# A change to a kernel

A Trainium2 kernel in raw Bass. Each change is traced through the code before it is run; then its result is given, and at the end why.

## The inputs

The reference program's inputs, by name, type and shape:

~~~text
x: float32 [6250, 256]
src: int32 [100000]
dst: int32 [100000]
edge_type_16: int32 [100000]
L0_gnn_relvectors: float32 [16, 256]
L0_gnn_w_ih: float32 [768, 256]
L0_gnn_w_hh: float32 [768, 256]
L0_gnn_b_ih: float32 [768]
L0_gnn_b_hh: float32 [768]
L0_ffn_sW1: float32 [256, 256]
L0_ffn_sb1: float32 [256]
L0_ffn_sW2: float32 [256, 128]
L0_ffn_sb2: float32 [128]
L0_ffn_sW3: float32 [128, 256]
L0_ffn_sb3: float32 [256]
L0_ffn_eW1: float32 [4, 256, 128]
L0_ffn_eb1: float32 [4, 128]
L0_ffn_eW2: float32 [4, 128, 64]
L0_ffn_eb2: float32 [4, 64]
L0_ffn_eW3: float32 [4, 64, 256]
L0_ffn_eb3: float32 [4, 256]
L0_ffn_gW: float32 [256, 4]
L0_ffn_gb: float32 [4]
L1_gnn_W: float32 [256, 256]
L1_gnn_b: float32 [256]
L1_ffn_Wr: float32 [256, 8]
L1_ffn_br: float32 [8]
L1_ffn_ln_g: float32 [8, 256]
L1_ffn_ln_b: float32 [8, 256]
L1_ffn_W1: float32 [8, 256, 1024]
L1_ffn_b1: float32 [8, 1024]
L1_ffn_W2: float32 [8, 1024, 256]
L1_ffn_b2: float32 [8, 256]
~~~

## The kernel

This version passes the check below. Parts that the changes do not touch are left out, as marked.

~~~python
from contextlib import ExitStack
import concourse.bass as bass
from concourse import mybir
F32 = mybir.dt.float32
F16 = mybir.dt.float16
FR = mybir.dt.float32r
I32 = mybir.dt.int32
ALU = mybir.AluOpType
ACT = mybir.ActivationFunctionType
AX = mybir.AxisListType.X
ds = bass.ds
P = 128
N = 6250
D = 256
C = D // P
NE = 100000
RELS = 16
NT = (N + P - 1) // P
NPAD = NT * P
GW = 4
GROUPS = NT // GW
SIZES = [1] + [GW] * (GROUPS - 1) + [GW // 2] * 2
LAST = len(SIZES) - 1
W = GW * P
EP, EJ = 112, 7
CHUNKS = EP * EJ
U = 4
M = 8
MH = 8
LANDED = 4
BLOCKS = CHUNKS // U
PASS = -(-(BLOCKS + M) // M) * M
SPAN = 1024
KCOLS = (1 + PASS) * U
PARTS = 2
ROW = PARTS * D
TYPES = 32
SCALE = 2048.0
BIG = float(1 << 20)
EPS = 1e-5
H = 1024
HC = H // P
E0 = 4
G_HIGH, G_ONE, G_LOW, G_AGAIN, G_ROWS = 0, 4, 5, 9, 14
E1 = 8
TT = 256
SUB = TT // P
CAP = NPAD + TT
ECOLS = CAP // P
LCOLS = E1 * ECOLS + SUB
NROW = D + E1
TILES_MIN = 3
TURN_CREDIT = 3
CREDIT = 1
LOOP = "the loop's bounds and the edge windows keep it inside"
def program(nc, a, out):
    assert NT == GROUPS * GW + 1 and EP * EJ * P >= NE and BLOCKS % LANDED == 0 and BLOCKS % 2 == 0 and M == MH and PASS % M == 0
    def narrow(value, low, high):
        return nc.s_assert_within(value, low, high, skip_runtime_bounds_check_because=LOOP)
    with ExitStack() as ctx:
        def sem(name):
            return ctx.enter_context(nc.semaphore(name))
        def sb(name, shape, dt, where=None):
            return (where or ctx).enter_context(nc.sbuf_tensor(name, shape, dt))
        bank = [ctx.enter_context(nc.psum_tensor(f"bank{i}", [P, 512], F32)) for i in range(8)]
        free_after = nc.dram_tensor("free_after", (NT, PASS), I32).ap()
        table1 = nc.dram_tensor("table1", (NPAD, PARTS * D), F16).ap()
        table2 = nc.dram_tensor("table2", (NPAD, PARTS * D), F16).ap()
        normal = nc.dram_tensor("normal", (NPAD, NROW), F32).ap()
# ... lines 70 to 79 left out
        to_list = sb("to_list", [P, LCOLS], I32)
        from_list = sb("from_list", [P, LCOLS], I32)
        lists = sb("lists", [1, 3 * E1 + 1], I32)
        ts_idx = sb("ts_idx", [P, GW, E1], F32)
        def x_cols(first, count):
            return x_res[:, ds(first * D, count * D)]
# ... lines 86 to 104 left out
        def settled(eng):
            eng.sem_inc(waits_passed, 1)
        def halves(w):
            return [(half, 2 * half, min(2, w - 2 * half)) for half in range((w + 1) // 2)]
        class Chain:
            def __init__(self, eng, name, per):
                self.eng, self.sem, self.per = eng, sem(name), per
            def begin(self, round_):
                base = round_ * self.per
                self.base, self.n = base if isinstance(base, int) else self.eng.snap(base), 0
            def link(self, instruction):
                self.n += 1
                instruction.then_inc(self.sem, 1)
                self.eng.wait_ge(self.sem, self.base + self.n)
            def end(self):
                assert self.n <= self.per, self.n
                if self.n < self.per:
                    self.eng.sem_inc(self.sem, self.per - self.n)
        def size(g):
            return SIZES[g] if isinstance(g, int) else GW
        def first_tile(g):
            return NT - first_window(g) - size(g) if isinstance(g, int) else g * -GW + (NT - 1)
        def slot_of(g, i):
            return size(g) - 1 - i
        def first_window(g):
            return sum(SIZES[:g]) if isinstance(g, int) else g * GW - (GW - 1)
        def ln_stats(dve, chain, var_ready, std_ready, g, w, w0):
            ln_variance(dve, chain, var_ready, w, w0, stats, mean_var)
            ln_rstd_(dve, chain, std_ready, g, w, stdev, rstd)
        def ln_variance(dve, chain, var_ready, w, w0, stats_, mean_var_):
            settled(dve)
            for i in range(w):
                last = nc.vector.bn_stats(stats_[:, i, :], x_cols(w0 + i, 1))
            chain.link(last)
            settled(dve)
            for i in range(w):
                last = nc.vector.bn_aggr(mean_var_[:, i, :], stats_[:, i, :])
            last.then_inc(var_ready, 1)
        def ln_rstd_(dve, chain, std_ready, g, w, stdev_, rstd_):
            dve.wait_ge(std_ready, g + 1)
            chain.link(nc.vector.reciprocal(rstd_[:, 0:w], stdev_[:, 0:w]))
        def ln_apply(w0, w, out_=None, mean_var_=None, rstd_=None):
            out_, mean_var_, rstd_ = out_ or h4, mean_var_ or mean_var, rstd_ or rstd
            for i in range(w):
                last = nc.vector.tensor_scalar(out_[:, i, :], x_cols(w0 + i, 1), mean_var_[:, i, 0:1],
                                               rstd_[:, i:i + 1], ALU.subtract, ALU.mult)
            return last
        def ln_sqrt(act, var_ready, std_ready, g, w, mean_var_=None, stdev_=None, scaled=False):
            mean_var_, stdev_ = mean_var_ or mean_var, stdev_ or stdev
            act.wait_ge(var_ready, g + 1)
            nc.scalar.activation(stdev_[:, 0:w], mean_var_[:, 0:w, 1], ACT.Sqrt, bias=(eps_scaled if scaled else eps)[:, 0:1],
                                 scale=1.0 / SCALE ** 2 if scaled else 1.0).then_inc(std_ready, 1)
# ... lines 157 to 162 left out
        def layer_buffers(n, where):
            return (sb(f"rows{n}", [P, M * U, ROW], F16, where),
                    sb(f"onehot{n}", [P, MH * U, P], F16, where), sb(f"spare{n}", [P, 1], F32, where),
                    sb(f"stats{n}", [P, GW, 6], F32, where), sb(f"mean_var{n}", [P, GW, 2], F32, where),
                    sb(f"stdev{n}", [P, GW], F32, where), sb(f"rstd{n}", [P, GW], F32, where))
# ... lines 168 to 171 left out
        def wt(name, shape):
            weights[name] = sb(name, shape, F32, layer0)
            return weights[name]
        def split_wt(name, shape):
            return tuple(sb(f"{name}_{half}", shape, FR, layer0) for half in ("high", "low"))
# ... lines 177 to 207 left out
        mirror = sb("mirror", [P, EP], F32, setup)
        coli = sb("coli", [64, 4], I32, setup)
        tables = sb("tables", [1, 8, NT], F32, setup)
        seen_i = sb("seen_i", [1, NT], I32, setup)
        on_pass = sb("on_pass", [64, 2, NT], F32, setup)
        hot_words = onehot[:, :, :].rearrange("p s d -> p (s d)").bitcast(F32)
        upto, upto_i, base_i, free_i = (hot_words[:, k * PASS:(k + 1) * PASS] for k in range(4))
        upto_i, base_i, free_i = (v.bitcast(I32) for v in (upto_i, base_i, free_i))
        at_block = hot_words[:, 4 * PASS:6 * PASS].rearrange("p (k d) -> p k d", d=PASS)
        ring_words = rows[:, :, :].rearrange("p s d -> p (s d)").bitcast(F32)
# ... lines 218 to 226 left out
        def table1_groups(eng, stages):
            with eng.Fori(0, GROUPS // 2) as pair:
                both = [stages(pair * 2 + turn_, GW, turns[turn_]) for turn_ in range(2)]
                for steps in zip(*both):
                    for step in steps:
                        step()
            for step in stages(GROUPS, 1, turns[0]):
                step()
        assert GROUPS % 2 == 0
        edges_clear = sem("edges_clear")
# ... lines 237 to 257 left out
        EDGE_LOADS = 9
        with nc.Block() as block:
            @block.sync
            def _(sp):
# ... lines 262 to 279 left out
                def store(g, w, buffers):
                    part_ = buffers[5]
                    sp.wait_ge(s_lo, TURN_CREDIT + 2 * g + (2 if w > 1 else 1))
                    sp.dma_start(table1[ds(g * W, w * P), :].rearrange("(t p) d -> p t d", p=P),
                                 part_[:, 0:w, :]).then_inc(s_out, 16)
                    sp.wait_ge(s_out, 16 * g + 16)
                    sp.sem_inc(s_left, 1)
                table1_groups(sp, lambda g, w, buffers: [lambda: store(g, w, buffers)])
                sp.wait_ge(free_stored, 16)
            @block.gpsimd
# ... lines 290 to 318 left out
            def _(act):
                n = 0
                def load(dst, src):
                    nonlocal n
                    n += 1
                    act.dma_start(dst, src, allow_slow_non_contiguous=True).then_inc(loads_done, 16)
# ... lines 325 to 346 left out
                load(b_l2[:, 1:3], a["L0_ffn_eb2"].rearrange("(q r) k -> (r k) q", r=2))
                for at in (G_HIGH, G_LOW, G_AGAIN):
                    load(b_l3_raw[at:at + E0, :], a["L0_ffn_eb3"])
                for at in (G_ONE, G_AGAIN + E0):
                    load(b_l3_raw[at:at + 1, :], a["L0_ffn_sb3"].rearrange("(j p) -> j p", j=1))
                load(gb[:, :], a["L0_ffn_gb"].rearrange("(j p) -> j p", j=1).to_broadcast([P, E0]))
                load(br[:, :], a["L1_ffn_br"].rearrange("(j p) -> j p", j=1).to_broadcast([P, E1]))
                weights["loads"] = n
                def stages(g, w, buffers):
                    _, mean_var_, stdev_, _, h4_, part_ = buffers
                    def high():
                        for half, lo, k in halves(w):
                            act.wait_ge(s_h, g + 1)
                            act.wait_ge(s_left, g + CREDIT)
                            nc.scalar.activation(part_[:, lo:lo + k, 0:D], h4_[:, lo:lo + k, :],
                                                 ACT.Copy).then_inc(s_hi, 1)
                    return [lambda: ln_sqrt(act, s_var, s_std, g, w, mean_var_, stdev_, True), high]
                act.wait_ge(consts_ready, 4)
                act.sem_inc(s_lo, TURN_CREDIT)
# ... lines 366 to 381 left out
            def _(dve):
# ... lines 383 to 439 left out
                def scan(values, other, op):
                    step = 1
                    while step < NT:
                        nc.vector.tensor_copy(other[:, 0:step], values[:, 0:step])
                        chain.link(nc.vector.tensor_tensor(other[:, step:NT], values[:, step:NT],
                                                           values[:, 0:NT - step], op))
                        values, other, step = other, values, step * 2
                    return values
                nc.vector.tensor_copy(upto[:, :], upto_i[:, :])
# ... lines 449 to 496 left out
                def columns(first):
                    return ident[0:G_ROWS, first:first + E0].unsqueeze(2).to_broadcast([G_ROWS, E0, 64])
# ... lines 499 to 507 left out
                    def variance():
                        variance_chain.begin(g)
                        ln_variance(dve, variance_chain, s_var, w, g * GW, stats_, mean_var_)
                    def normalise():
                        rstd_chain.begin(g)
                        ln_rstd_(dve, rstd_chain, s_std, g, w, stdev_, rstd_)
                        nc.vector.tensor_copy(ln_mean[:, ds(g * GW, w)], mean_var_[:, 0:w, 0])
                        nc.vector.tensor_scalar(ln_rstd[:, ds(g * GW, w)], rstd_[:, 0:w], 1.0 / SCALE, None, ALU.mult)
                        dve.wait_ge(s_hi, TURN_CREDIT + 2 * g - 2)
                        ln_apply(g * GW, w, h4_, mean_var_, rstd_).then_inc(s_h, 1)
                    def first_rest():
                        dve.wait_ge(s_h, g + 1)
                        for half, lo, k in halves(w):
                            dve.wait_ge(s_hi, TURN_CREDIT + 2 * g + half + 1)
                            nc.vector.tensor_tensor(part_[:, lo:lo + k, D:2 * D], h4_[:, lo:lo + k, :],
                                                    part_[:, lo:lo + k, 0:D], ALU.subtract).then_inc(s_lo, 1)
# ... lines 524 to 599 left out
            def __init__(self, name, table, with_types):
                self.table, self.with_types = table, with_types
                self.landed = [sem(f"{name}_rows_landed{m}") for m in range(LANDED)]
                self.rows_ready = sem(name + "_rows_ready")
                self.frees = sem(name + "_frees")
                self.used = sem(name + "_used")
                self.hot = sem(name + "_onehot_ready")
                self.done = sem(name + "_window_done")
                self.evacuated = sem(name + "_window_evacuated")
        def window_first(eng, t):
            return eng.value_load(windows[0:1, ds(t, 1)], min_val=0, max_val=NT * PASS)
        def ring(eng, n, blocks):
            return narrow(eng.snap((n % blocks) * U), 0, (blocks - 1) * U)
        def pool_chunks(pool, q, run):
            count = pool.value_load(passes[0:1, 0:1], min_val=1, max_val=NT)
            with pool.Fori(0, count) as p:
                pool.dma_start(frees[:, :], free_after[ds(p, 1), :]).then_inc(q.frees, 16)
                pool.wait_ge(q.frees, p * 16 + 16)
                settled(pool)
                def ready(i, blocks):
                    pool.wait_ge(q.landed[i % LANDED],
                                 p * (BLOCKS // LANDED * 16 * U) + (i // LANDED + 1) * (16 * U))
                    pool.sem_inc(q.rows_ready, blocks)
                def free(i):
                    pool.wait_ge(q.used, pool.value_load(frees[0:1, i:i + 1], min_val=1, max_val=NT * (PASS + 1) + MH))
                    settled(pool)
                free(0)
                for i in range(BLOCKS):
                    for s in range(U):
# ... lines 629 to 631 left out
                        nc.gpsimd.indirect_dma_start(
                            out=rows[:, k % (M * U), 0:ROW], out_offset=None, in_=q.table,
                            in_offset=bass.IndirectOffsetOnAxis(srcT[:, k:k + 1], axis=0)).then_inc(q.landed[i % LANDED], 16)
                    if i + 1 < BLOCKS:
                        free(i + 1)
                    if i % run == run - 1 or i == BLOCKS - 1:
                        ready(i, 1 if i < BLOCKS - 1 else 1 + PASS - BLOCKS)
        def dve_onehots(dve, q, t, late):
            if late:
                blocks = dve.value_load(windows[0:1, ds(t + NT, 1)], min_val=1, max_val=PASS + 1)
                with dve.If(blocks > MH):
                    dve_onehots_of(dve, q, t, MH, blocks)
            else:
                dve_onehots_of(dve, q, t, 0, dve.value_load(early[0:1, ds(t, 1)], min_val=1, max_val=MH))
        def dve_onehots_of(dve, q, t, j0, j1):
            before = dve.snap(window_first(dve, t) + t)
            first = narrow(dve.value_load(windows[0:1, ds(t + 2 * NT, 1)]), 0, PASS)
            base = tbase[:, ds(t, 1)]
            def block_onehots(j):
# ... lines 651 to 665 left out
        def summed(t):
            return bank[5 + t % 2]
        counted = bank[7]
        def pe_window(pe, q, t, acc):
            first = window_first(pe, t)
            blocks = pe.value_load(windows[0:1, ds(t + NT, 1)], min_val=1, max_val=PASS + 1)
            ring_rows, hots = (ring_[:, :, :].rearrange("p s d -> p (s d)") for ring_ in (rows, onehot))
            nc.tensor.matmul(acc[:, 0:ROW], zlhs, zrhs[:, 0:ROW], start=True, stop=False, skip_group_check=True)
# ... lines 674 to 695 left out
        def pe_windows(pe, q, g, i, banks):
            t = first_window(g) + i
            only = isinstance(g, int) and g == 0
            if q.with_types and t >= 2:
                pe.wait_ge(q.evacuated, t - 1)
            if not q.with_types and not (isinstance(t, int) and t < GW):
                pe.wait_ge(q.evacuated, t + 1 - GW)
            if not q.with_types and only:
                i = GW - 1
            pe_window(pe, q, t, summed(t) if q.with_types else banks[i])
        def router_buffers(name, where, experts):
            f = {k: sb(f"{name}_{k}", [P, GW, experts], F32, where) for k in ("lg", "ex", "p", "c", "eq1", "eq2", "p2")}
            f.update({k: sb(f"{name}_{k}", [P, GW], F32, where) for k in ("m", "m1", "m2", "i", "s", "w1", "w2", "e")})
            return f
        def router_logits(f, chain, logits, bias, w, experts):
            lg = f["lg"][:, 0:w, 0:experts]
            chain.link(nc.vector.tensor_tensor(lg, logits.rearrange("p (t e) -> p t e", e=experts),
                                               bias[:, :].unsqueeze(1).to_broadcast([P, w, experts]), ALU.add))
            chain.link(nc.vector.tensor_reduce(f["m"][:, 0:w], lg, AX, ALU.max))
            m = f["m"][:, 0:w].unsqueeze(2).to_broadcast([P, w, experts])
            return nc.vector.tensor_tensor(lg, lg, m, ALU.subtract)
        def router_choice(f, chain, w, experts):
            def wide(v):
                return v[:, 0:w].unsqueeze(2).to_broadcast([P, w, experts])
# ... lines 720 to 748 left out
        S = {n: sem("d_" + n) for n in names}
# ... lines 750 to 752 left out
        def per_half(w):
            return 1 if w > 2 else 2
        def pe_d0(pe, g, w):
            pe.wait_ge(S["h4_ready"], g + 1)
            for c in range(C):
                for i in range(w):
                    last = nc.tensor.transpose(bank[c][:, i * P:(i + 1) * P], h4_in[:, i, c * P:(c + 1) * P], ident[:, :])
            last.then_inc(S["hT_ps"], 1)
        def pe_d1(pe, g, w):
# ... lines 762 to 781 left out
            def products(acc, o, terms, begin, end, waits=()):
                steps = [(w_half, m_half, k) for w_, m_ in terms
                         for w_half, m_half in ((w_[0], m_[0]), (w_[1], m_[0]), (w_[0], m_[1])) for k in range(C)]
                for at, (w_half, m_half, k) in enumerate(steps):
                    for where, name in waits:
                        if where == at:
                            pe.wait_ge(S[name], g + 1)
                    last = nc.tensor.matmul(acc, w_half[:, k, o:o + P], m_half[:, k, 0:n],
                                            start=begin and at == 0, stop=end and at == len(steps) - 1)
                return last
            hidden, inputs = (whhT, (t_high, t_low)), (wihT, (red_high, red_low))
# ... lines 793 to 811 left out
        def pe_d2(pe, g, w):
            n = w * P
            pe.wait_ge(S["hnew"], 2 * g + 2)
            for i in range(w):
                for c in range(C):
                    o = (i % 2) * D + c * P
                    last = nc.tensor.transpose(bank[3 + i // 2][:, o:o + P], nT[:, c, i * P:(i + 1) * P], ident[:, :])
            last.then_inc(S["back_ps"], 1)
        def turn(g, w, b0, b1, ready, done, pe):
            pe.wait_ge(S[ready], g + 1)
            for c, b in enumerate((b0, b1)):
                for i in range(w):
                    last = nc.tensor.transpose(bank[b][:, i * P:(i + 1) * P], h4[:, i, c * P:(c + 1) * P], ident[:, :])
            last.then_inc(S[done], 1)
# ... lines 826 to 865 left out
            def l3(half_of, j, weight, begin, end):
                for half, lo, k in halves(w):
                    for i in range(lo, lo + k):
                        last = nc.tensor.matmul(bank[3 + half][:, (i - lo) * D:(i - lo + 1) * D],
                                                half_of[:, j, i * P:(i + 1) * P], weight, start=begin and i == lo,
                                                stop=end, skip_group_check=True)
                    if end:
                        last.then_inc(S["l3_ps"], per_half(w))
# ... lines 874 to 891 left out
        def act_d0(act, g, w):
            n = w * P
            act.wait_ge(S["hT_ps"], g + 1)
            for c in range(C):
                last = nc.scalar.activation(t_high[:, c, 0:n], bank[c][:, 0:n], ACT.Copy)
            last.then_inc(S["hT_high"], 1)
# ... lines 898 to 921 left out
        def act_d2(act, g, w):
            ln_sqrt(act, S["x1_var"], S["x1_std"], g, w)
        def act_turned(act, g, w, b0, b1, done_ps, done_sb):
            act.wait_ge(S[done_ps], g + 1)
            for c, b in enumerate((b0, b1)):
                last = nc.scalar.activation(t0[:, c, 0:w * P], bank[b][:, 0:w * P], ACT.Copy)
            last.then_inc(S[done_sb], 1)
# ... lines 929 to 959 left out
        def act_d5(act, g, w):
            act.wait_ge(S["table2_out"], 16 * g + 16)
            act.wait_ge(S["h2_ready"], g + 1)
            for half, lo, k in halves(w):
                nc.scalar.activation(part[:, lo:lo + k, 0:D], h4[:, lo:lo + k, :],
                                     ACT.Copy).then_inc(S["hi_done"], per_half(w))
            act.wait_ge(S["lo_done"], CREDIT + 2 * g + 2)
            act.dma_start(table2[ds(first_tile(g) * P, w * P), :].rearrange("(t p) d -> p t d", p=P),
                          part[:, 0:w, :]).then_inc(S["table2_out"], 16)
        def normalised(dve, g, w):
            dve.wait_ge(S["hT_ps"], g)
            for i in range(w):
                t = first_tile(g) + i
                last = nc.vector.tensor_scalar(h4_in[:, i, :], x_cols(t, 1), ln_mean[:, ds(t, 1)], ln_rstd[:, ds(t, 1)],
                                               ALU.subtract, ALU.mult)
            last.then_inc(S["h4_ready"], 1)
        def dve_low(dve, g, w, low, high, b0, b1, high_name, low_name):
            dve.wait_ge(S[high_name], g + 1)
            for c, b in enumerate((b0, b1)):
                last = nc.vector.tensor_tensor(low[:, c, 0:w * P], bank[b][:, 0:w * P], high[:, c, 0:w * P].bitcast(F32),
                                               ALU.subtract)
            last.then_inc(S[low_name], 1)
# ... lines 982 to 1043 left out
            def a2_rest(j):
                dve.wait_ge(S["l2_act"], 6 * g + 4 + j)
                nc.vector.tensor_tensor(a2_low[:, j, 0:w * P], a2T[:, j, 0:w * P], a2_high[:, j, 0:w * P].bitcast(F32),
                                        ALU.subtract).then_inc(S["gated"], 1)
# ... lines 1048 to 1066 left out
        def dve_d5(dve, chain, g, w):
            for half, lo, k in halves(w):
                dve.wait_ge(S["hi_done"], CREDIT + 2 * g + half + 1)
                nc.vector.tensor_tensor(part[:, lo:lo + k, D:2 * D], h4[:, lo:lo + k, :],
                                        part[:, lo:lo + k, 0:D], ALU.subtract).then_inc(S["lo_done"], per_half(w))
        def act_emptied1(act, g, i):
            if i != 2:
                act_empty(act, g, i)
# ... lines 1075 to 1085 left out
        def evacuate1(dve, g, i):
            if i != 2:
                dve_empty(dve, g, i)
        def dve_empty(dve, g, i):
            t = first_window(g) + i
            dve.wait_ge(q1.done, t + 1)
            dve.wait_ge(S["high_out"], t + 1)
            nc.vector.tensor_tensor(red4[:, slot_of(g, i), :], red4[:, slot_of(g, i), :], summed(t)[:, D:ROW],
                                    ALU.add).then_inc(q1.evacuated, 1)
        def nothing(g, w):
            return None
# ... lines 1097 to 1136 left out
        with nc.Block() as block:
            @block.gpsimd
            def _(pool):
                pool_chunks(pool, q1, 2)
            @block.tensor
            def _(pe):
                pe.sem_inc(q1.used, MH)
                run_graph(lambda g, i: pe_windows(pe, q1, g, i, None),
                          [lambda g, w, f=f: f(pe, g, w) for f in (pe_d1, pe_d2, pe_d3, pe_d4)] + [nothing], pe)
            @block.scalar
            def _(act):
                act.sem_inc(S["hi_done"], CREDIT)
                act.sem_inc(S["lo_done"], CREDIT)
                act.dma_start(spare[:, 0:1], zeros[:, 0:1], allow_slow_non_contiguous=True).then_inc(S["table2_out"], 16)
                run_graph(lambda g, i: act_emptied1(act, g, i),
                          [lambda g, w, f=f: f(act, g, w) for f in (act_d1, act_d2, act_d3, act_d4, act_d5)], act)
                act.wait_ge(S["table2_out"], 16 * (LAST + 2))
            @block.vector
            def _(dve):
                chain = Chain(dve, "layer0_chain", 64)
                for at in (G_ONE, G_AGAIN + E0):
                    nc.vector.memset(gate_rows[:, :, at:at + 1].bitcast(F32), 1.0)
                normalised(dve, 0, 1)
                run_graph(dve_gather(dve, q1, evacuate1),
                          [lambda g, w, f=f: f(dve, chain, g, w) for f in (dve_d1, dve_d2, dve_d3, dve_d4, dve_d5)], dve)
        layer0.close()
        ffn = ctx.enter_context(ExitStack())
        W1 = sb("W1", [P, C, H], F32, ffn)
        W2 = sb("W2", [P, HC, D], F32, ffn)
        W1_high, W1_low = ([sb(f"W1_{n}0", [P, C, H], FR, ffn)] for n in ("high", "low"))
        W2_high, W2_low = ([sb(f"W2_{n}0", [P, HC, D], FR, ffn)] for n in ("high", "low"))
        b2 = [sb(f"b2_{b}", [P, D], F32, ffn) for b in range(2)]
        b1 = [sb(f"b1_{b}", [P, HC], F32, ffn) for b in range(2)]
        lng = [sb(f"lng_{b}", [P, 2 * C], F32, ffn) for b in range(2)]
        names = ("raw_loaded small_loaded first_raw_loaded first_small_loaded high_ready weights_ready xs_loaded xs_turned share_taken rows_known xe_high "
                 "xe_ready g1_ps gelu_done hid_high hid_ready y_ps y_ready y_out expert_done out_begun base_loaded base_summed rows_kept").split()
        X = {n: sem("x_" + n) for n in names}
        SMALL = 4
        def expert_loads(b, e):
            raw = ((W1[:, :, :], a["L1_ffn_W1"][ds(e, 1), :, :].rearrange("a (c p) h -> p (a c) h", p=P)),
                   (W2[:, :, :], a["L1_ffn_W2"][ds(e, 1), :, :].rearrange("a (c p) h -> p (a c) h", p=P)))
            small = ((b1[b][:, :], a["L1_ffn_b1"][ds(e, 1), :].rearrange("a (c p) -> p (a c)", p=P)),
                     (b2[b][:, :], a["L1_ffn_b2"][ds(e, 1), :].to_broadcast([P, D])),
                     (lng[b][:, 0:C], a["L1_ffn_ln_g"][ds(e, 1), :].rearrange("a (c p) -> p (a c)", p=P)),
                     (lng[b][:, C:2 * C], a["L1_ffn_ln_b"][ds(e, 1), :].rearrange("a (c p) -> p (a c)", p=P)))
            assert len(small) == SMALL
            return raw, small
        def first_expert(e):
            return "first_" if isinstance(e, int) and e == 0 else ""
        def load_raw(eng, e):
            for dst, src in expert_loads(0, e)[0]:
                eng.dma_start(dst, src, allow_slow_non_contiguous=True).then_inc(X[first_expert(e) + "raw_loaded"], 16)
        def load_small(eng, b, e):
            for dst, src in expert_loads(b, e)[1]:
                eng.dma_start(dst, src, allow_slow_non_contiguous=True).then_inc(X[first_expert(e) + "small_loaded"], 16)
        def small_loaded(eng, e):
            eng.wait_ge(X["first_small_loaded"], 16 * SMALL)
            if not first_expert(e):
                eng.wait_ge(X["small_loaded"], e * (16 * SMALL))
        def act_split(act, b, e):
            act.wait_ge(X[first_expert(e) + "raw_loaded"], e * 32 if not first_expert(e) else 32)
            nc.scalar.activation(W1_high[b][:, :, :], W1[:, :, :], ACT.Copy).then_inc(X["high_ready"], 1)
            nc.scalar.activation(W2_high[b][:, :, :], W2[:, :, :], ACT.Copy).then_inc(X["high_ready"], 1)
        def dve_split_first(dve, b, e):
            dve.wait_ge(X["high_ready"], e * 2 + 1)
            nc.vector.tensor_tensor(W1_low[b][:, :, :], W1[:, :, :], W1_high[b][:, :, :].bitcast(F32),
                                    ALU.subtract).then_inc(X["weights_ready"], 1)
        def dve_split_second(dve, b, e):
            dve.wait_ge(X["high_ready"], e * 2 + 2)
            nc.vector.tensor_tensor(W2_low[b][:, :, :], W2[:, :, :], W2_high[b][:, :, :].bitcast(F32),
                                    ALU.subtract).then_inc(X["weights_ready"], 1)
# ... lines 1208 to 1220 left out
        pos_f = sb("pos_f", [P, GW, 2], F32, layer1)
        pos = sb("pos", [P, 2 * GW], I32, layer1)
        high = sb("high", [P, 2 * GW], I32, layer1)
        high_f = sb("high_f", [P, 2 * GW], F32, layer1)
        low_f = sb("low_f", [P, 2 * GW], F32, layer1)
# ... lines 1226 to 1234 left out
        R = {n: sem("r_" + n) for n in names}
# ... lines 1236 to 1265 left out
        def pe_e2(pe, g, w):
            flat = chosen[:, 0:w, :].rearrange("p t e -> p (t e)")
            pe.wait_ge(R["chosen_ready"], g + 1)
            nc.tensor.matmul(bank[2][:, W // 4:W // 4 + w * E1], ustrict[:, :], flat, start=True, stop=True)
            nc.tensor.matmul(bank[2][:, W // 2:W // 2 + w * E1], ones[:, :], flat, start=True, stop=True).then_inc(R["rank_ps"], 1)
        def pe_e3(pe, g, w):
            first, last_ = isinstance(g, int) and g == 0, isinstance(g, int) and g == LAST
            for k in range(2 * w):
                pe.wait_ge(R["lists_hot"], first_window(g) * 2 + k + 1)
                nc.tensor.matmul(bank[3][:, 0:LCOLS - SUB], lowhot[:, k, :], highhot[:, k, :],
                                 start=first and k == 0, stop=last_ and k == 2 * w - 1,
                                 skip_group_check=True).then_inc(R["listed"], 1)
        def act_e0(act, g, w):
            act.wait_ge(R["sumsT_ps"], g + 1)
            for c in range(C):
                last = nc.scalar.activation(sumsT[:, c, 0:w * P], bank[c][:, 0:w * P], ACT.Copy)
            last.then_inc(R["sumsT_sb"], 1)
            ln_sqrt(act, R["var"], R["std"], g, w)
        def act_e1(act, g, w):
            n = w * P
            act.wait_ge(R["xnT_ps"], g + 1)
            for c in range(C):
                last = nc.scalar.activation(xnT[:, c, 0:n], bank[c][:, 0:n], ACT.Copy)
            last.then_inc(R["xnT_sb"], 1)
            act.wait_ge(R["lg_ready"], g + 1)
            nc.scalar.activation(f1["ex"][:, 0:w, :], f1["lg"][:, 0:w, :], ACT.Exp).then_inc(R["ex_ready"], 1)
        def act_e3(act, g, w):
            act.wait_ge(R["xn_ready"], g + 1)
            act.wait_ge(R["gates_ready"], g + 1)
            act.dma_start(normal[ds(first_tile(g) * P, w * P), :].rearrange("(t p) d -> p t d", p=P),
                          xn[:, 0:w, :]).then_inc(R["xn_out"], 16)
# ... lines 1297 to 1366 left out
        def evacuate2(dve, g, i):
            t = first_window(g) + i
            acc = BANKS2[i] if not (isinstance(t, int) and t == 0) else BANKS2[GW - 1]
            dve.wait_ge(q2.done, t + 1)
            dve.wait_ge(R["high_out"], t + 1)
            nc.vector.tensor_tensor(sums4[:, slot_of(g, i), :], sums4[:, slot_of(g, i), :], acc[:, D:ROW],
                                    ALU.add).then_inc(q2.evacuated, 1)
        def act_high_out(act, g, i):
            t = first_window(g) + i
            acc = BANKS2[i] if not (isinstance(t, int) and t == 0) else BANKS2[GW - 1]
            act.wait_ge(q2.done, t + 1)
            if not (isinstance(g, int) and g == 0):
                act.wait_ge(R["sumsT_ps"], g)
            nc.scalar.activation(sums4[:, slot_of(g, i), :], acc[:, 0:D], ACT.Copy).then_inc(R["high_out"], 1)
        with nc.Block() as block:
# ... lines 1382 to 1393 left out
            def _(pool):
                nc.gpsimd.iota(from_list[:, :], pattern=[[1, LCOLS]], base=0,
                               channel_multiplier=0).then_inc(R["cols_ready"], 1)
                pool_chunks(pool, q2, 3)
            @block.tensor
            def _(pe):
                pe.sem_inc(q2.used, MH)
                steps = [lambda g, w: pe_e0(pe, g, w), lambda g, w: pe_e1(pe, g, w), lambda g, w: pe_e2(pe, g, w), lambda g, w: pe_e3(pe, g, w), nothing]
                run_graph(lambda g, i: pe_windows(pe, q2, g, i, BANKS2), steps, pe)
            @block.scalar
            def _(act):
                act.dma_start(gcn_b[:, :], a["L1_gnn_b"].rearrange("(j p) -> j p", j=1).to_broadcast([P, D]),
                              allow_slow_non_contiguous=True).then_inc(R["gcn_b_loaded"], 16)
                load_raw(act, 0)
                load_small(act, 0, 0)
                act_split(act, 0, 0)
                run_graph(lambda g, i: act_high_out(act, g, i), [lambda g, w: act_e0(act, g, w), lambda g, w: act_e1(act, g, w),
                                              nothing, lambda g, w: act_e3(act, g, w), nothing], act)
                act.wait_ge(R["xn_out"], 16 * (LAST + 1))
            @block.vector
            def _(dve):
# ... lines 1415 to 1420 left out
                dve.wait_ge(R["cols_ready"], 1)
                nc.vector.tensor_copy(iota_cols[:, :], from_list[:, :])
                start.link(nc.vector.tensor_copy(place_f[:, :], place[:, :]))
                dve.sem_inc(R["cols_ready"], 1)
                chain = Chain(dve, "layer1_chain", 64)
                run_graph(dve_gather(dve, q2, evacuate2),
                          [lambda g, w, f=f: f(dve, chain, g, w) for f in (dve_e1, dve_e2, dve_e3)] + [nothing, nothing], dve)
                rows_i, tiles_i = lists[0:1, 0:E1], lists[0:1, E1:2 * E1]
                start.link(nc.vector.tensor_tensor(rows_i, count[0:1, :], region[0:1, :], ALU.subtract))
                start.link(nc.vector.tensor_scalar(tiles_i, rows_i, float(TT - 1), float(TILES_MIN * TT), ALU.add, ALU.max))
                start.link(nc.vector.tensor_single_scalar(tiles_i, tiles_i, TT.bit_length() - 1, ALU.arith_shift_right))
                start.link(nc.vector.memset(lists[0:1, 2 * E1:2 * E1 + 1], 0))
                for e in range(E1):
                    start.link(nc.vector.tensor_tensor(lists[0:1, 2 * E1 + e + 1:2 * E1 + e + 2],
                                                       lists[0:1, 2 * E1 + e:2 * E1 + e + 1],
                                                       lists[0:1, E1 + e:E1 + e + 1], ALU.add))
                listed = bank[3][:, 0:LCOLS - SUB]
                all_, empty = slice(0, LCOLS - SUB), slice(LCOLS - SUB, LCOLS)
                nc.vector.memset(to_list[:, empty], NPAD)
                nc.vector.memset(from_list[:, empty], 0)
                dve.wait_ge(R["listed"], 2 * NT)
                nc.vector.tensor_scalar(past_end[:, all_], listed, 0.0, float(NPAD), ALU.is_equal, ALU.mult)
                start.link(nc.vector.tensor_scalar(from_list[:, all_], listed, 1.0, 0.0, ALU.subtract, ALU.max))
                nc.vector.tensor_tensor(to_list[:, all_], from_list[:, all_], past_end[:, all_], ALU.add)
        layer1.close()
        for halves_, name, shape in ((W1_high, "W1_high1", [P, C, H]), (W1_low, "W1_low1", [P, C, H]),
                                     (W2_high, "W2_high1", [P, HC, D]), (W2_low, "W2_low1", [P, HC, D])):
            halves_.append(sb(name, shape, FR, ffn))
        xs = sb("xs", [P, SUB, NROW], F32, ffn)
        ys = sb("ys", [P, SUB, D], F32, ffn)
        rows_of, rows_before, to_new, to_old = (sb(name, [P, SUB], I32, ffn) for name in
                                                ("rows_of", "rows_before", "to_new", "to_old"))
        base = sb("base", [P, SUB, D], F32, ffn)
        xe = sb("xe", [P, C, TT], F32, ffn)
        xe_high, xe_low = (sb(f"xe_{n}", [P, C, TT], FR, ffn) for n in ("high", "low"))
        hid = sb("hid", [P, HC, TT], F32, ffn)
        hid_high, hid_low = (sb(f"hid_{n}", [P, HC, TT], FR, ffn) for n in ("high", "low"))
        share, share_of_tile = (sb(name, [P, SUB], F32, ffn) for name in ("share", "share_of_tile"))
        PAIRS = HC // 2
        def expert_tiles(eng, body, before_expert=None, beside=(), after_expert=None):
            with eng.Fori(0, E1 // 2) as pair:
                for b in range(2):
                    e = pair * 2 + b
                    if before_expert:
                        before_expert(b, e, pair)
                    tiles = eng.value_load(lists[0:1, ds(e + E1, 1)], min_val=TILES_MIN, max_val=NPAD // TT + 1)
                    first = eng.value_load(lists[0:1, ds(e + 2 * E1, 1)], min_val=0, max_val=E1 * (NPAD // TT + 1))
                    for j, step in enumerate(beside):
                        body(b, e, j, eng.snap(first + j), lambda: step(b, e, pair))
                    with eng.Fori(len(beside), tiles) as j:
                        body(b, e, j, eng.snap(first + j), lambda: None)
                    if after_expert:
                        after_expert(b, e, pair)
        def all_tiles(eng):
            return eng.value_load(lists[0:1, 3 * E1:3 * E1 + 1], min_val=TILES_MIN * E1, max_val=E1 * (NPAD // TT + 1))
        def weights_ready(eng):
            return lambda b, e, pair: eng.wait_ge(X["weights_ready"], e * 2 + 2)
        def expert_ready(eng):
            def ready(b, e, pair):
                eng.wait_ge(X["weights_ready"], e * 2 + 2)
                eng.wait_ge(X["first_small_loaded"], 16 * SMALL)
                eng.wait_ge(X["small_loaded"], e * (16 * SMALL) + CREDIT)
            return ready
        def unless_last(eng, b, pair, step):
            if b == 0:
                step()
            else:
                with eng.If(pair < E1 // 2 - 1):
                    step()
        with nc.Block() as block:
            @block.sync
# ... lines 1492 to 1498 left out
                        settled(sp)
                        def next_small():
                            sp.wait_ge(X["weights_ready"], e * 2 + 4)
                            settled(sp)
                            load_small(sp, 1 - b, narrow(e + 1, 1, E1 - 1))
                        unless_last(sp, b, pair, next_small)
                        with sp.If(pair < E1 // 2 - 1):
                            load_raw(sp, narrow(e + 2, 2, E1 - 1))
            @block.gpsimd
            def _(pool):
                def load(n, at):
                    pool.wait_ge(X["xs_turned"], n + CREDIT)
                    pool.wait_ge(X["share_taken"], n + CREDIT)
                    settled(pool)
                    nc.gpsimd.tensor_copy(rows_of[:, :], from_list[:, at]).then_inc(X["rows_known"], 1)
                    pool.wait_ge(X["rows_known"], n + 1)
                    settled(pool)
                    for s in range(SUB):
                        nc.gpsimd.indirect_dma_start(
                            out=xs[:, s, :], out_offset=None, in_=normal,
                            in_offset=bass.IndirectOffsetOnAxis(rows_of[:, s:s + 1], axis=0)).then_inc(X["xs_loaded"], 16)
                def store(n):
                    for s in range(SUB):
                        pool.wait_ge(X["y_ready"], n * SUB + s + 1)
                        settled(pool)
                        nc.gpsimd.indirect_dma_start(
                            out=out, out_offset=bass.IndirectOffsetOnAxis(to_old[:, s:s + 1], axis=0),
                            in_=ys[:, s, :], in_offset=None, bounds_check=N - 1, oob_is_err=False).then_inc(X["y_out"], 16)
                def load_base(n):
                    pool.wait_ge(X["rows_kept"], n + 1)
                    pool.wait_ge(X["y_out"], n * (16 * SUB) + 16 * SUB)
                    settled(pool)
                    for s in range(SUB):
                        nc.gpsimd.indirect_dma_start(
                            out=base[:, s, :], out_offset=None, in_=out,
                            in_offset=bass.IndirectOffsetOnAxis(rows_before[:, s:s + 1], axis=0),
                            bounds_check=N - 1, oob_is_err=False).then_inc(X["base_loaded"], 16)
                def tile(b, e, j, n, step):
                    at = ds(narrow(pool.snap(e * ECOLS + j * SUB), 0, LCOLS - SUB), SUB)
                    load(n, at)
                    pool.wait_ge(X["out_begun"], 16 * (LAST + 1))
                    settled(pool)
                    store(n)
                    load_base(n)
                expert_tiles(pool, tile)
                n = all_tiles(pool)
                load(n, slice(LCOLS - SUB, LCOLS))
                store(n)
                load_base(n)
                store(n + 1)
                pool.wait_ge(X["y_out"], n * (16 * SUB) + 2 * 16 * SUB)
                pool.wait_ge(X["xs_loaded"], n * (16 * SUB) + 16 * SUB)
            @block.tensor
            def _(pe):
                def turn_tile(n):
                    pe.wait_ge(X["xs_loaded"], n * (16 * SUB) + 16 * SUB)
                    for c in range(C):
                        for s in range(SUB):
                            o = c * TT + s * P
                            last = nc.tensor.transpose(bank[0][:, o:o + P], xs[:, s, c * P:(c + 1) * P],
                                                       ident[:, :])
                    last.then_inc(X["xs_turned"], 1)
                def halves_product(acc, weights_, moving, start, stop):
                    w_high, w_low = weights_
                    m_high, m_low = moving
                    nc.tensor.matmul(acc, w_high, m_high, start=start, stop=False)
                    nc.tensor.matmul(acc, w_high, m_low, start=False, stop=False)
                    return nc.tensor.matmul(acc, w_low, m_high, start=False, stop=stop)
                def tile(b, e, j, n, step):
                    pe.wait_ge(X["xe_ready"], n + 1)
                    for hc in range(HC):
                        if hc % 2 == 0:
                            pe.wait_ge(X["gelu_done"], n * HC + hc + 2)
                        o = (hc % 2) * TT
                        for c in range(C):
                            block_ = slice(hc * P, (hc + 1) * P)
                            last = halves_product(bank[1 + hc // 2][:, o:o + TT],
                                                  (W1_high[b][:, c, block_], W1_low[b][:, c, block_]),
                                                  (xe_high[:, c, :], xe_low[:, c, :]), c == 0, c == C - 1)
                        if hc % 2 == 1:
                            last.then_inc(X["g1_ps"], 1)
                    turn_tile(n + 1)
                    pe.wait_ge(X["y_ready"], n * SUB + 2 * SUB)
                    for hc in range(HC):
                        if hc % 2 == 0:
                            pe.wait_ge(X["hid_ready"], n * PAIRS + hc // 2 + 1)
                        for s in range(SUB):
                            tokens = slice(s * P, (s + 1) * P)
                            last = halves_product(bank[5 + s][:, 0:D], (hid_high[:, hc, tokens], hid_low[:, hc, tokens]),
                                                  (W2_high[b][:, hc, :], W2_low[b][:, hc, :]), hc == 0, hc == HC - 1)
                    last.then_inc(X["y_ps"], 1)
                def expert_end(b, e, pair):
                    nc.tensor.matmul(bank[7][:, 0:P], zeros[:, 0:P], zeros[:, 0:P], start=True,
                                     stop=True).then_inc(X["expert_done"], 1)
# ... lines 1593 to 1597 left out
                turn_tile(0)
                expert_tiles(pe, tile, weights_ready(pe), (), expert_end)
            @block.scalar
            def _(act):
                act.sem_inc(X["gelu_done"], HC)
                def tile(b, e, j, n, step):
                    for pair in range(PAIRS):
                        act.wait_ge(X["g1_ps"], n * PAIRS + pair + 1)
                        for hc in (2 * pair, 2 * pair + 1):
                            o = (hc % 2) * TT
                            nc.scalar.activation(hid[:, hc, :], bank[1 + pair][:, o:o + TT], ACT.Gelu,
                                                 bias=b1[b][:, hc:hc + 1]).then_inc(X["gelu_done"], 1)
                        act.wait_ge(X["gelu_done"], n * HC + HC + 2 * pair + 2)
                        both = slice(2 * pair, 2 * pair + 2)
                        nc.scalar.activation(hid_high[:, both, :], hid[:, both, :], ACT.Copy).then_inc(X["hid_high"], 1)
                    step()
                expert_tiles(act, tile, expert_ready(act), (lambda b, e, pair: unless_last(
                    act, b, pair, lambda: act_split(act, 1 - b, e + 1)),))
            @block.vector
            def _(dve):
                def results_out(n, b):
                    dve.wait_ge(X["base_loaded"], n * (16 * SUB) + 16 * SUB)
                    dve.wait_ge(X["rows_kept"], n + 1)
                    for s in range(SUB):
                        nc.vector.scalar_tensor_tensor(base[:, s, :], b2[b][:, :], share_of_tile[:, s:s + 1], base[:, s, :],
                                                       ALU.mult, ALU.add).then_inc(X["base_summed"], 1)
                    dve.wait_ge(X["y_out"], n * (16 * SUB) + 16 * SUB)
                    nc.vector.tensor_copy(to_old[:, :], to_new[:, :])
                    dve.wait_ge(X["y_ps"], n + 1)
                    dve.wait_ge(X["base_summed"], n * SUB + SUB)
                    for s in range(SUB):
                        nc.vector.scalar_tensor_tensor(ys[:, s, :], bank[5 + s][:, 0:D], share_of_tile[:, s:s + 1],
                                                       base[:, s, :], ALU.mult, ALU.add).then_inc(X["y_ready"], 1)
                def tile(b, e, j, n, step):
                    at = ds(narrow(dve.snap(e * ECOLS + j * SUB), 0, LCOLS - SUB), SUB)
                    dve.wait_ge(X["xs_turned"], CREDIT + n + 1)
                    dve.wait_ge(X["rows_kept"], n + 1)
                    settled(dve)
                    nc.vector.tensor_copy(share[:, :], xs[:, :, ds(e + D, 1)].rearrange("p s a -> p (s a)")).then_inc(X["share_taken"], 1)
                    for c in range(C):
                        last = nc.vector.tensor_scalar(xe[:, c, :], bank[0][:, c * TT:(c + 1) * TT], lng[b][:, c:c + 1],
                                                       lng[b][:, C + c:C + c + 1], ALU.mult, ALU.add)
                    last.then_inc(X["xe_high"], 1)
                    dve.wait_ge(X["xe_high"], 2 * n + 1)
                    nc.vector.tensor_copy(xe_high[:, :, :], xe[:, :, :]).then_inc(X["xe_high"], 1)
                    dve.wait_ge(X["xe_high"], 2 * n + 2)
                    nc.vector.tensor_tensor(xe_low[:, :, :], xe[:, :, :], xe_high[:, :, :].bitcast(F32),
                                            ALU.subtract).then_inc(X["xe_ready"], 1)
                    step()
                    results_out(n, 1 - b if isinstance(j, int) and j == 0 else b)
                    dve.wait_ge(X["y_ready"], n * SUB + 2 * SUB)
                    dve.wait_ge(X["share_taken"], CREDIT + n + 1)
                    settled(dve)
                    nc.vector.tensor_copy(to_new[:, :], to_list[:, at])
                    nc.vector.tensor_copy(share_of_tile[:, :], share[:, :])
                    nc.vector.tensor_copy(rows_before[:, :], from_list[:, at]).then_inc(X["rows_kept"], 1)
                    for pair in range(PAIRS):
                        dve.wait_ge(X["hid_high"], n * PAIRS + pair + 1)
                        both = slice(2 * pair, 2 * pair + 2)
                        nc.vector.tensor_tensor(hid_low[:, both, :], hid[:, both, :], hid_high[:, both, :].bitcast(F32),
                                                ALU.subtract).then_inc(X["hid_ready"], 1)
                dve.sem_inc(X["share_taken"], CREDIT)
                nc.vector.tensor_copy(to_new[:, :], to_list[:, LCOLS - SUB:LCOLS])
                nc.vector.tensor_copy(to_old[:, :], to_list[:, LCOLS - SUB:LCOLS])
                nc.vector.memset(b2[1][:, :], 0.0)
                nc.vector.memset(ys[:, :, :], 0.0).then_inc(X["y_ready"], SUB)
                nc.vector.memset(rows_before[:, :], 0)
                nc.vector.memset(share_of_tile[:, :], 0.0).then_inc(X["rows_kept"], 1)
                def second_rest(rest):
                    return lambda b, e, pair: unless_last(dve, b, pair, lambda: rest(dve, 1 - b, e + 1))
                expert_tiles(dve, tile, expert_ready(dve),
                             (lambda b, e, pair: None, second_rest(dve_split_first), second_rest(dve_split_second)))
                n = all_tiles(dve)
                results_out(n, 1)
        ffn.close()
_INS = ["x", "src", "dst", "edge_type_16", "L0_gnn_relvectors", "L0_gnn_w_ih", "L0_gnn_w_hh", "L0_gnn_b_ih",
        "L0_gnn_b_hh", "L0_ffn_sW1", "L0_ffn_sb1", "L0_ffn_sW2", "L0_ffn_sb2", "L0_ffn_sW3", "L0_ffn_sb3",
        "L0_ffn_eW1", "L0_ffn_eb1", "L0_ffn_eW2", "L0_ffn_eb2", "L0_ffn_eW3", "L0_ffn_eb3", "L0_ffn_gW",
        "L0_ffn_gb", "L1_gnn_W", "L1_gnn_b", "L1_ffn_Wr", "L1_ffn_br", "L1_ffn_ln_g", "L1_ffn_ln_b",
        "L1_ffn_W1", "L1_ffn_b1", "L1_ffn_W2", "L1_ffn_b2"]
def kernel(**inputs):
    import numpy as _np
    import concourse.bacc as _bacc
    from concourse import mybir as _mybir
    from concourse.bass_utils import run_bass_kernel_spmd as _run
    nc = _bacc.Bacc("TRN2", target_bir_lowering=False, num_devices=1)
    arrays, args = {}, {}
    for name in _INS:
        v = _np.ascontiguousarray(inputs[name])
        arrays[f"in_{name}_dram"] = v
        args[name] = nc.dram_tensor(f"in_{name}_dram", v.shape, _mybir.dt.from_np(v.dtype), kind="ExternalInput").ap()
    out = nc.dram_tensor("out_0_dram", (N, D), _mybir.dt.float32, kind="ExternalOutput").ap()
    program(nc, args, out)
    r = _run(nc, [arrays], core_ids=[0])
    return r.results[0]["out_0_dram"]
~~~

## The check

Each version is built for the chip and then run in the instruction-level simulator with its race detector on. The run must end, and the outputs must be finite and agree with the reference within bounds. A version can fail by a data race, a semaphore race, a deadlock, NaN or inf, wrong values, a read of memory that it has not written, or a refusal by the build. The simulator fills memory that was never written with NaN and refuses most reads of bytes that still belong to an earlier tile.

## Change 1, to the kernel above

~~~diff
--- before.py
+++ after.py
@@ -1526,7 +1526,6 @@
                             in_=ys[:, s, :], in_offset=None, bounds_check=N - 1, oob_is_err=False).then_inc(X["y_out"], 16)
                 def load_base(n):
                     pool.wait_ge(X["rows_kept"], n + 1)
-                    pool.wait_ge(X["y_out"], n * (16 * SUB) + 16 * SUB)
                     settled(pool)
                     for s in range(SUB):
                         nc.gpsimd.indirect_dma_start(
@@ -1539,8 +1538,13 @@
                     pool.wait_ge(X["out_begun"], 16 * (LAST + 1))
                     settled(pool)
                     store(n)
+                    step()
                     load_base(n)
-                expert_tiles(pool, tile)
+                nothing_yet = (lambda b, e, pair: None)
+                def expert_before_is_out(b, e, pair):
+                    n = pool.value_load(lists[0:1, ds(e + 2 * E1, 1)], min_val=0, max_val=E1 * (NPAD // TT + 1))
+                    pool.wait_ge(X["y_out"], n * (16 * SUB) + 2 * 16 * SUB)
+                expert_tiles(pool, tile, None, (nothing_yet, expert_before_is_out))
                 n = all_tiles(pool)
                 load(n, slice(LCOLS - SUB, LCOLS))
                 store(n)
~~~

### Trace

1. Hunks.
- Hunk 1 removes `pool.wait_ge(X["y_out"], n * (16 * SUB) + 16 * SUB)` from `load_base`. It touches `y_out`, the gathers from `out` into `base`, and the scatters of `store` into `out`.
- Hunk 2 adds `step()` between `store(n)` and `load_base(n)` in the GpSimd `tile`, and passes two `beside` steps. For j = 0 the step does nothing. For j = 1 it loads `first` from `lists[2*E1 + e]` and waits for `y_out >= first*32 + 64`.

2. Counts of the passing code, with SUB = 2.
- `store(n)` issues two scatters, each `then_inc(X["y_out"], 16)`, so 32 per store.
- The removed wait, 32n + 32, means that `store(n)` has landed. `results_out(n)` waits for the same value before `tensor_copy(to_old, to_new)`, which presumes a start of 0. The start value is set, if at all, in lines left out.
- VectorE's memset of `ys` gives `y_ready` 2. `store(0)` needs 1 and 2, `store(1)` needs 3 and 4 (from `results_out(0)`), and `store(n)` needs `results_out(n-1)`.
- `results_out(n)` runs before tile n's copies into `to_new` and `rows_before`, so it handles tile n-1. Hence `store(n)` writes the rows of tile n-2, and `load_base(n)`, after `rows_kept >= n + 1`, reads the rows of tile n-1.

3. Does the new wait cover the data across experts? Take expert e with first tile f.
- `load_base(f)` (j = 0) reads rows of tile f-1, which belongs to the previous expert.
- `load_base(f+1)` (j = 1) reads rows of tile f, the first of the new expert. It needs tile f-1 written, which is `store(f+1)`, complete at 32(f+1) + 32 = 32f + 64. The new wait equals that.
- For j ≥ 2, `store(n)` and `load_base(n)` handle tiles n-2 and n-1 of one expert, which by intent hold different tokens.
- `TILES_MIN = 3` gives every expert tiles j = 0, 1, 2, so `Fori(2, tiles)` is well formed.
- The operand is legal: `value_load` of `lists` repeats the one in `expert_tiles`. The cross-expert values close at 32f + 64.

4. Can the new wait hang? At e = 0, j = 1 it needs `y_out >= 64`, and `store(0)` and `store(1)` were both issued by the same queue before it. At f = 3 it needs 160, which is stores 0 to 4, again already issued. It cannot block for ever.

5. Is the same-n pair still ordered? Trip n = 0: `store(0)` scatters with `to_old` = NPAD = 6272, above `bounds_check` 6249, so it is skipped. `load_base(0)` reads row 0 of `out`. Trip n = 2 (no wait): `store(2)` scatters tile 0's rows into `out`, and `load_base(2)` at once gathers tile 1's rows from `out`. The Trainium skill, "DMA: Bandwidth & Descriptors", states that the same queue does not order two DMAs. The rows differ, apart from padding: `from_list` is `max(listed - 1, 0)`, so an empty slot reads row 0. If token 0 is in tile n-2 and tile n-1 of that expert has empty slots, a write and a read of row 0 are unordered. This depends on routing. The tail has the same shape: `store(n)` then `load_base(n)` with no wait.

6. Which waits went with the removed line? It also held back later increments of `y_out`. VectorE's `results_out(n)` waits for `y_out >= 32n + 32`. `store(n+1)` waits for `y_ready >= 2n + 3`, which `results_out(n)` raises only after that wait. So `store(n+1)` cannot fill the count meant for `store(n)` when n ≥ 0: `store(1)` follows VectorE's wait for 32. The new wait at 32f + 64 is passed before `store(f+2)` is issued. `y_out` stays unambiguous.

7. Other state guarded by the removed wait.
- `base`: `load_base(n)` overwrites what `results_out(n-1)` read. `store(n)` waits for `y_ready >= 2n + 2`, and `rows_kept >= n + 1` follows VectorE's `y_ready` wait, so this is closed.
- `base_loaded`: `load_base(n+1)` follows `rows_kept >= n + 2`, after VectorE's wait on 32n + 32, so the count is unambiguous.
- `ys` and `to_old`: these are rewritten in `results_out(n)` only after its `y_out` wait.
- `load_base(f)` against `store(f-1)`: `store(f)` needs `results_out(f-1)`, which waited for `store(f-1)`.

8. When does step 5 bite? An expert's padding sits at its list end: tile count is `max(ceil(rows/256), 3)`. With 6250 tokens at two choices over 8 experts, that is about 1562 rows and 7 tiles, and only the last tile is padded. `first_tile` runs the tiles from high to low, so token 0 is probably listed in the final group and lands near the list end. It then sits in the last tile, or in the one before it when few rows spill over. In the last tile L, `load_base(L+1)` reads row 0 and `store(L+2)` writes it, after `base_loaded`, which is ordered. In tile L-1, `store(L+1)` writes row 0 while `load_base(L+1)` reads it as padding, unordered, since L+1 is j = 0 or the tail. The list order is set in `dve_e3`, which is partly left out.

9. Weighing. No hang and no ambiguous semaphore count was found, and real cross-expert rows are closed by the wait at 32f + 64. What remains is a scatter into `out` and a gather from `out` in flight together at every trip with j ≠ 1, certain on every schedule from n = 2 onward. No printed line orders them, both name the whole of `out`, and the padded read of row 0 can overlap in bytes. The Trainium skill does not say how finely the detector tracks indirect accesses. The forecast is a data race on `out` between `store(n)` and `load_base(n)`.

Verdict before the run: it fails with a data race (chance of passing: 42 in 100).

### Result

The version failed with a data race.

~~~text
RaceCondition: Single-core race (core 0)
READ(out_0_dram) without proper synchronization with prior op WRITE(out_0_dram) that updates x_y_out to 704, but this READ only waited on x_y_out >= 672. Both are SDMA packets (numbered per (queue, engine) ring, over the whole run, in the order their producers registered them): prior is packet #1699 on SWDGE queue 0 (qPoolDynamic) engine 12; current is packet #1700 on SWDGE queue 0 (qPoolDynamic) engine 8: different SDMA engines of one queue, and nothing but a waited semaphore orders packets across engines. Remedy: wait the earlier DMA's semaphore before issuing the later one, or keep every pa [cut]
Prior Instruction I-42438 :  PL DMACopy out=[dt.float32@out_0_dram_set:[[256, 6250], [1, 256]]] in=[dt.float32@ys_set+256:[[512, 128], [1, 256]], dt.int32@to_old_set+1:[[2, 128], [1, 1]], R[Pool_val_6249_42436]] queue=qPoolDynamic mode=Copy oob_is_err=False cce_op=AluOpType.bypass single_packet=False ant_dge_precooked=False  update:S[x_y_out]+=16
Current Instruction I-42443 :  PL DMACopy out=[dt.float32@base_set:[[512, 128], [1, 256]]] in=[dt.float32@out_0_dram_set:[[256, 6250], [1, 256]], dt.int32@rows_before_set:[[2, 128], [1, 1]], R[Pool_val_6249_42441]] queue=qPoolDynamic mode=Copy oob_is_err=False cce_op=AluOpType.bypass single_packet=False ant_dge_precooked=False  update:S[x_base_loaded]+=16
~~~

## Trying a fix

Steps 5 and 8 found it. The message, cut after its remedy, pairs `store(21)`'s second scatter (`x_y_out` to 704) with `load_base(21)`'s first gather, covered only to 672. Likely bytes: padded row 0. Giving `rows_before` the out-of-range `to_list` padding removes that read and keeps the overlap.

~~~diff
--- before.py
+++ after.py
@@ -1655,5 +1655,5 @@
                     nc.vector.tensor_copy(to_new[:, :], to_list[:, at])
                     nc.vector.tensor_copy(share_of_tile[:, :], share[:, :])
-                    nc.vector.tensor_copy(rows_before[:, :], from_list[:, at]).then_inc(X["rows_kept"], 1)
+                    nc.vector.tensor_copy(rows_before[:, :], to_list[:, at]).then_inc(X["rows_kept"], 1)
                     for pair in range(PAIRS):
                         dve.wait_ge(X["hid_high"], n * PAIRS + pair + 1)
~~~

An empty slot now names 6272, above `N - 1`, so its gather is skipped; real rows of neighbouring tiles within an expert are distinct. `load_base(0)` still fills all of `base` from row 0, so skipped slots hold finite stale values, and `to_old` discards their results. No count or space changes. The risks are a detector that treats skipped indices as accesses, or an overlap other than padding. The first failure coming as late as tile 21 speaks against both. Chance of passing: 83 in 100.

The patched version passed the check.

The pass confirms the padded read of row 0: the edit changes the index in empty slots alone and adds no wait (not run on a chip). The patch cures the fault and gives up no overlap. The tail uses the same `rows_before`, so no other place needs mending. The forecast's "tile 21" means trip 21, whose store writes tile 19. That real rows of neighbouring tiles within an expert are distinct rests on the partly left-out `dve_e3`; the pass agrees with it for this input. Skipped slots now keep stale values in `base`, which `load_base(0)` first fills.

## Why change 1 failed

The message and the Trainium skill, "DMA: Bandwidth & Descriptors", agree on the rule: one queue does not order a DMA's read after an earlier DMA's write, and a waited semaphore does. In the passing kernel the removed wait in `load_base` ordered every gather from `out` after the scatters of the same trip's store.

As the row is 0, only the checker objects: by the code, a padded slot's result is scattered with index 6272 and dropped (not run on a chip).

The trace in hindsight. Steps 5 and 8 decided it.

Step 9 is false as a ranking of the fault: "certain on every schedule from n = 2 onward". The first report is at n = 21, and the patched version leaves the same pairs unwaited and passes. That both "name the whole of `out`" is therefore not the cause.

The runs settle two doubts. The detector goes by the rows addressed, and the counts in the message fit a `y_out` start of 0.

Step 8 guessed token 0's place in the list and the 7 tiles per expert, where `dve_e3` is partly left out. Trip 21 fits that guess without proving it.

To carry over. When a wait between an indirect scatter and an indirect gather of one tensor is dropped because their rows differ, work out which index the padded slots carry on each side. A clamp to row 0 makes padding read a live row, while an index above `bounds_check` is skipped where `oob_is_err=False`.
